# Stand-alone semaphore waits in the router pass (sync-engine stores, reloads and weight stores; vector-engine normalisation, top-8 and key building)

A Trainium2 kernel in raw Bass, reviewed for correctness before it was run.

## The reference

~~~python
import numpy as np
import jax
import jax.numpy as jnp
def _softmax(x, axis=-1):
    return jax.nn.softmax(x, axis=axis)
def _gelu(x):
    return jax.nn.gelu(x, approximate=True)
def _silu(x):
    return jax.nn.silu(x)
def _sigmoid(x):
    return jax.nn.sigmoid(x)
def _layernorm(x, axis=-1, eps=1e-05):
    m = jnp.mean(x, axis=axis, keepdims=True)
    v = jnp.var(x, axis=axis, keepdims=True)
    return (x - m) / jnp.sqrt(v + eps)
def _scatter_add(tgt, idx, src, axis=0):
    return tgt.at[idx].add(src)
def _segment_sum(src, seg, n):
    return jax.ops.segment_sum(src, seg, n)
kernel_name = 'mk_prb_d1_jaxref_r2_31404b'
def setup_inputs(seed: int=0):
    np.random.seed(seed)
    _w = jnp.asarray
    def _L0_attn_setup():
        import jax, jax.numpy as jnp
        import numpy as np
        D_MODEL = 1024
        NHEAD = 16
        LN_EPS = 1e-05
        key = jax.random.key(seed)
        ks = jax.random.split(key, 6)
        scale = 1.0 / np.sqrt(D_MODEL)
        return {'x': jax.random.normal(ks[0], (4, 2048, D_MODEL), dtype=jnp.float32), 'Wq': jax.random.normal(ks[1], (D_MODEL, D_MODEL), dtype=jnp.float32) * scale, 'Wv': jax.random.normal(ks[2], (D_MODEL, D_MODEL), dtype=jnp.float32) * scale, 'Wg': jax.random.normal(ks[3], (D_MODEL, D_MODEL), dtype=jnp.float32) * scale, 'Wo': jax.random.normal(ks[4], (D_MODEL, D_MODEL), dtype=jnp.float32) * scale, 'beta': jnp.full((NHEAD,), -0.2, dtype=jnp.float32), 'ln_g': jnp.ones((D_MODEL,), dtype=jnp.float32), 'ln_b': jnp.zeros((D_MODEL,), dtype=jnp.float32)}
    _L0_attn_in = _L0_attn_setup()
    def _L0_ffn_setup():
        import jax, jax.numpy as jnp
        import numpy as np
        B, S, D = (1, 512, 1024)
        E, K, F = (64, 8, 384)
        C = 128
        def _moe(x, router_w, w1, v1, w2):
            T = x.shape[0]
            logits = x @ router_w.T
            probs = jax.nn.softmax(logits, axis=-1)
            wts, idx = jax.lax.top_k(probs, K)
            wts = wts / jnp.sum(wts, axis=-1, keepdims=True)
            R = T * K
            e_flat = idx.reshape(-1)
            tok = jnp.arange(R) // K
            order = jnp.argsort(e_flat)
            e_s, tok_s = (e_flat[order], tok[order])
            w_s = wts.reshape(-1)[order]
            counts = jnp.bincount(e_flat, length=E)
            starts = jnp.cumsum(counts) - counts
            pos = jnp.arange(R) - starts[e_s]
            valid = pos < C
            pos_c = jnp.minimum(pos, C - 1)
            xg = jnp.zeros((E, C, D), x.dtype).at[e_s, pos_c].add(jnp.where(valid[:, None], x[tok_s], 0.0))
            h = jax.nn.silu(jnp.einsum('ecd,efd->ecf', xg, w1)) * jnp.einsum('ecd,efd->ecf', xg, v1)
            y = jnp.einsum('ecf,efd->ecd', h, w2)
            yr = y[e_s, pos_c] * jnp.where(valid, w_s, 0.0)[:, None]
            return jnp.zeros((T, D), x.dtype).at[tok_s].add(yr)
        key = jax.random.key(seed)
        k0, k1, k2, k3, k4 = jax.random.split(key, 5)
        return {'hidden_states': jax.random.normal(k0, (B, S, D), jnp.float32), 'router_w': jax.random.normal(k1, (E, D), jnp.float32) * 0.02, 'w1': jax.random.normal(k2, (E, F, D), jnp.float32) * 0.02, 'v1': jax.random.normal(k3, (E, F, D), jnp.float32) * 0.02, 'w2': jax.random.normal(k4, (E, F, D), jnp.float32) * 0.02}
    _L0_ffn_in = _L0_ffn_setup()
    _d = {'L0_attn_x': _L0_attn_in['x'], 'L0_attn_Wq': _L0_attn_in['Wq'], 'L0_attn_Wv': _L0_attn_in['Wv'], 'L0_attn_Wg': _L0_attn_in['Wg'], 'L0_attn_Wo': _L0_attn_in['Wo'], 'L0_attn_beta': _L0_attn_in['beta'], 'L0_attn_ln_g': _L0_attn_in['ln_g'], 'L0_attn_ln_b': _L0_attn_in['ln_b'], 'L0_ffn_router_w': _L0_ffn_in['router_w'], 'L0_ffn_w1': _L0_ffn_in['w1'], 'L0_ffn_v1': _L0_ffn_in['v1'], 'L0_ffn_w2': _L0_ffn_in['w2']}
    _x0 = _d['L0_attn_x']
    _d['L0_attn_x'] = jax.random.normal(jax.random.fold_in(jax.random.key(seed), 1), (4, 1024, 1024), dtype=_x0.dtype)
    del _x0
    return _d
def reference(L0_attn_x, L0_attn_Wq, L0_attn_Wv, L0_attn_Wg, L0_attn_Wo, L0_attn_beta, L0_attn_ln_g, L0_attn_ln_b, L0_ffn_router_w, L0_ffn_w1, L0_ffn_v1, L0_ffn_w2):
    def _L0_attn_ref(x, Wq, Wv, Wg, Wo, beta, ln_g, ln_b):
        import jax, jax.numpy as jnp
        import numpy as np
        D_MODEL = 1024
        NHEAD = 16
        LN_EPS = 1e-05
        B, S, D = x.shape
        H = NHEAD
        Dh = D // H
        q = (x @ Wq).reshape(B, S, H, Dh)
        v = (x @ Wv).reshape(B, S, H, Dh)
        lam = jax.nn.sigmoid(beta)[None, :, None]
        v_t = jnp.moveaxis(v, 1, 0)
        def step(prev, vt):
            new = lam * prev + vt
            return (new, new)
        _, rest = jax.lax.scan(step, v_t[0], v_t[1:])
        states = jnp.concatenate([v_t[:1], rest], axis=0)
        states = jnp.moveaxis(states, 0, 1)
        y = (q * states).reshape(B, S, D)
        mu = jnp.mean(y, axis=-1, keepdims=True)
        var = jnp.var(y, axis=-1, keepdims=True)
        y = (y - mu) * jax.lax.rsqrt(var + LN_EPS) * ln_g + ln_b
        gate = jax.nn.silu(x @ Wg)
        y = y * gate
        return y @ Wo
    def _L0_ffn_ref(hidden_states, router_w, w1, v1, w2):
        import jax, jax.numpy as jnp
        import numpy as np
        B, S, D = (1, 512, 1024)
        E, K, F = (64, 8, 384)
        C = 128
        def _moe(x, router_w, w1, v1, w2):
            T = x.shape[0]
            logits = x @ router_w.T
            probs = jax.nn.softmax(logits, axis=-1)
            wts, idx = jax.lax.top_k(probs, K)
            wts = wts / jnp.sum(wts, axis=-1, keepdims=True)
            R = T * K
            e_flat = idx.reshape(-1)
            tok = jnp.arange(R) // K
            order = jnp.argsort(e_flat)
            e_s, tok_s = (e_flat[order], tok[order])
            w_s = wts.reshape(-1)[order]
            counts = jnp.bincount(e_flat, length=E)
            starts = jnp.cumsum(counts) - counts
            pos = jnp.arange(R) - starts[e_s]
            valid = pos < C
            pos_c = jnp.minimum(pos, C - 1)
            xg = jnp.zeros((E, C, D), x.dtype).at[e_s, pos_c].add(jnp.where(valid[:, None], x[tok_s], 0.0))
            h = jax.nn.silu(jnp.einsum('ecd,efd->ecf', xg, w1)) * jnp.einsum('ecd,efd->ecf', xg, v1)
            y = jnp.einsum('ecf,efd->ecd', h, w2)
            yr = y[e_s, pos_c] * jnp.where(valid, w_s, 0.0)[:, None]
            return jnp.zeros((T, D), x.dtype).at[tok_s].add(yr)
        b, s, d = hidden_states.shape
        x = hidden_states.transpose(1, 0, 2).reshape(s * b, d)
        out = _moe(x, router_w, w1, v1, w2)
        return out.reshape(s, b, d).transpose(1, 0, 2)
    x = L0_attn_x
    xn = _layernorm(x, axis=-1)
    x = x + _L0_attn_ref(xn, L0_attn_Wq, L0_attn_Wv, L0_attn_Wg, L0_attn_Wo, L0_attn_beta, L0_attn_ln_g, L0_attn_ln_b) + _L0_ffn_ref(xn, L0_ffn_router_w, L0_ffn_w1, L0_ffn_v1, L0_ffn_w2)
    return x
_drawn_inputs = setup_inputs
def setup_inputs(seed=0):
    import zlib
    import numpy as np
    out = dict(_drawn_inputs(seed))
    spreads = {'L0_attn_beta': (-0.20000000298023224, 0.6),
     'L0_attn_ln_g': (1.0, 0.2),
     'L0_attn_ln_b': (0.0, 0.1)}
    factors = {'L0_ffn_router_w': 3.898, 'L0_ffn_w1': 3.554, 'L0_ffn_v1': 3.427, 'L0_ffn_w2': 3.444}
    for name, (base, spread) in spreads.items():
        noise = np.random.default_rng([zlib.crc32(name.encode()), seed]).standard_normal(out[name].shape)
        drawn = base * np.exp(spread * noise) if base else spread * noise
        out[name] = jnp.asarray(drawn.astype(out[name].dtype))
    for name, factor in factors.items():
        out[name] = (out[name] * factor).astype(out[name].dtype)
    return out
~~~

## The kernel before

This version passed the check below.

Parts that the change does not touch are left out, as marked.

~~~python
from contextlib import ExitStack
import numpy as np
import concourse.bass as bass
from concourse import mybir
F32 = mybir.dt.float32
F32R = mybir.dt.float32r
I32 = mybir.dt.int32
ALU = mybir.AluOpType
ACT = mybir.ActivationFunctionType
AX_X = mybir.AxisListType.X
P = 128
TB = 512
NT = TB // P
SLOTS = 128
TOPK = 8
SEL = 64
EPB = 9
PIECES = 6
NEG = -3.0e38
EPS = 1e-5
def build(nc, x, proj_w, ew, router, lam_in, g_in, b_in, out, batches, seq, experts):
    D = x.shape[1]
    KC = D // P
    FF = ew.shape[3] * 4 // (KC * 2)
    FC = FF // P
    NTOK = batches * seq
    NB = NTOK // TB
    assert seq == 2 * TB and KC == 8 and experts == (NB - 1) * EPB + 1 and experts <= SEL
    PW = ew.shape[3]
    PK = KC // 4
    assert PW == PK * 2 * FF == FC * (D // 2)
    XW = D + SEL
    HT = 2 * TB * batches
    NPJ = 4 * KC
    RN = 1.0 / D
    ctx = ExitStack()
    with ctx:
        sem_of = {}
        def sem(name):
            sem_of[name] = ctx.enter_context(nc.semaphore(name))
# ... lines 41 to 43 left out
        slab = ctx.enter_context(nc.sbuf_tensor("slab", [P, slab_bytes // 4], F32))
# ... lines 45 to 129 left out
        psX = ctx.enter_context(nc.psum_tensor("psX", [P, 2, TB], F32))
        psH = ctx.enter_context(nc.psum_tensor("psH", [P, 2, TB], F32))
        psY = ctx.enter_context(nc.psum_tensor("psY", [P, 2, TB], F32))
        psA = ctx.enter_context(nc.psum_tensor("psA", [P, 2, TB], F32))
        chunks = lambda ps: ps[:, :, :].rearrange("p a (b c) -> p (a b) c", c=P)
        scratch = nc.dram_tensor("xn_scratch", (NTOK, XW), F32).ap()
# ... lines 136 to 138 left out
        s_lam = sem("s_lam")
        s_rhi, s_rlo = sem("s_rhi"), sem("s_rlo")
        s_xld = [sem(f"s_xld{u}") for u in range(8)]
        s_xst = [sem(f"s_xst{u}") for u in range(8)]
        s_wst = sem("s_wst")
        s_wtf = sem("s_wtf")
        s_x0 = sem("s_x0")
        s_bn = sem("s_bn")
        s_rs = sem("s_rs")
        s_xn = sem("s_xn")
        s_pT = sem("s_pT")
        s_phi, s_plo = sem("s_phi"), sem("s_plo")
        s_rt = sem("s_rt")
        s_lgT = sem("s_lgT")
        s_lt = sem("s_lt")
        s_shf = sem("s_shf")
        s_ex = sem("s_ex")
        s_tk = sem("s_tk")
        s_mk = sem("s_mk")
        s_wm = sem("s_wm")
        s_mT = sem("s_mT")
        s_key = sem("s_key")
        s_ext = sem("s_ext")
        s_l1 = sem("s_l1")
        s_l2 = sem("s_l2")
        s_mrg = sem("s_mrg")
        s_lf = sem("s_lf")
        s_lfT = sem("s_lfT")
        s_ix = sem("s_ix")
        s_pw = [sem(f"s_pw{u}") for u in range(2)]
        s_pwhi, s_pwlo = sem("s_pwhi"), sem("s_pwlo")
        s_pj = sem("s_pj")
        s_vq = sem("s_vq")
        s_go = sem("s_go")
        s_car = sem("s_car")
        s_st0 = sem("s_st0")
        s_sq = sem("s_sq")
        s_sum0 = sem("s_sum0")
        s_sum = sem("s_sum")
        s_smm = sem("s_smm")
        s_col = sem("s_col")
        s_rsy = sem("s_rsy")
        s_dg = sem("s_dg")
        s_bc = sem("s_bc")
        s_z = sem("s_z")
        s_zhi, s_zlo = sem("s_zhi"), sem("s_zlo")
        s_oT = sem("s_oT")
        s_oTT = sem("s_oTT")
        s_ot = sem("s_ot")
        s_acc = sem("s_acc")
        s_otf = sem("s_otf")
        s_xnl = sem("s_xnl")
        s_xT = sem("s_xT")
        s_xhi, s_xlo = sem("s_xhi"), sem("s_xlo")
        s_ew = [sem(f"s_ew{u}") for u in range(3)]
        s_ewhi, s_ewlo = sem("s_ewhi"), sem("s_ewlo")
        s_ewu = sem("s_ewu")
        s_gi = sem("s_gi")
        s_g = sem("s_g")
        s_w = sem("s_w")
        s_gT = sem("s_gT")
        s_ghi, s_glo = sem("s_ghi"), sem("s_glo")
        s_si = sem("s_si")
        s_hh = sem("s_hh")
        s_hT = sem("s_hT")
        s_hhi, s_hlo = sem("s_hhi"), sem("s_hlo")
        s_ys = sem("s_ys")
        s_sci = sem("s_sci")
        s_sc = sem("s_sc")
        s_ysf = sem("s_ysf")
        s_passed = sem("s_passed")
        N_PAR = 4
        TKS = 7
        def n1(j, mm, a):
            return NPJ * j + 6 * mm + a
        def half1(j, mm, a):
            return (NPJ // 2) * j + 3 * mm + a // 2
        def n2(j, mm, w):
            return NPJ * j + 3 * KC + 2 * mm + w
        def half2(j, mm):
            return (NPJ // 2) * j + 3 * KC // 2 + mm
        def phases(eng, block):
            block(0, None, False)
            with eng.Fori(1, NB - 1) as j:
                block(j, EPB * (j - 1), False)
            block(NB - 1, EPB * (NB - 2), True)
        def each_qvg(eng, body):
            with eng.Fori(0, KC // 2) as mm:
                body(mm)
        def each_out(eng, last, body):
            if last:
                with eng.Fori(0, KC // 2 - 2) as mm:
                    body(mm, True, True)
                body(KC // 2 - 2, False, True)
                body(KC // 2 - 1, False, False)
            else:
                with eng.Fori(0, KC // 2) as mm:
                    body(mm, True, True)
        def row_of(pp, h, s):
            return (NB - 1 - h) * TB + s * P - pp * (2 * TB)
        def wait_alone(eng, semaphore, value):
            eng.wait_ge(semaphore, value)
            eng.sem_inc(s_passed, 1)
        block = ctx.enter_context(nc.Block())
        @block.sync
        def _(sp):
            sp.sem_inc(s_xT, 1)
            sp.sem_inc(s_wtf, 2)
            sp.dma_start(lam[:, :], lam_in).then_inc(s_par, 16)
            sp.dma_start(ln_g[:, :], g_in).then_inc(s_par, 16)
            sp.dma_start(ln_b[:, :], b_in).then_inc(s_par, 16)
            sp.dma_start(r_raw[:, :, :], router).then_inc(s_par, 16)
            def load_x(row, u):
                sp.dma_start(xt[:, u, :], x[bass.ds(row, P), :]).then_inc(s_xld[u], 16)
            for u in range(8):
                load_x(row_of(0, u // NT, u % NT), u)
            def router_pair(pp, more):
                def store(h):
                    for s in range(NT):
                        u = NT * h + s
                        sp.wait_ge(s_xn, 8 * pp + u + 1)
                        sp.dma_start(scratch[bass.ds(row_of(pp, h, s), P), 0:D],
                                     xt[:, u, :]).then_inc(s_xst[u], 16)
                def reload(h):
                    for s in range(NT):
                        u = NT * h + s
                        sp.wait_ge(s_xst[u], 16 * (pp + 1))
                        sp.wait_ge(s_pT, 8 * pp + u + 1)
                        load_x(row_of(pp + 1, h, s), u)
                def store_w(h):
                    sp.wait_ge(s_wm, 2 * pp + h + 1)
                    for s in range(NT):
                        sp.dma_start(scratch[bass.ds(row_of(pp, h, s), P), D:XW],
                                     wt[:, h, s, :]).then_inc(s_wst, 16)
                    sp.wait_ge(s_wst, 16 * NT * (2 * pp + h + 1))
                    sp.sem_inc(s_wtf, 1)
                store(0)
                store(1)
                if more:
                    reload(0)
                store_w(0)
                if more:
                    reload(1)
                store_w(1)
            def load_proj(slot, row, n_prev=None):
                if n_prev is not None:
                    sp.wait_ge(s_pwlo, n_prev)
                sp.dma_start(pw_raw[:, slot, :, :].rearrange("p k c -> p (k c)"),
                             proj_w[row, :, :]).then_inc(s_pw[slot], 16)
            def load_piece(e, c, n_prev=None):
                if n_prev is not None:
                    sp.wait_ge(s_ewlo, n_prev)
                sp.dma_start(ew_raw[:, c % 3, :], ew[e, c, :, :]).then_inc(s_ew[c % 3], 16)
            def pieces(e, nxt, first):
                for c in range(3):
                    if first and nxt:
                        load_piece(e + 1, c, PIECES * e + 3 + c + 1)
                    if not first:
                        load_piece(e + 1, 3 + c, PIECES * (e + 1) + c + 1)
            with sp.Fori(0, NB // 2 - 1) as pp:
                router_pair(pp, True)
            router_pair(NB // 2 - 1, False)
            for u in range(8):
                sp.wait_ge(s_xst[u], 16 * (NB // 2))
            load_proj(0, 0)
            load_proj(1, 1)
            for b in range(NB):
                sp.dma_start(out[b * TB:(b + 1) * TB, :], x[b * TB:(b + 1) * TB, :]).then_inc(s_x0, 16)
            load_proj(0, 2, 1)
            load_proj(1, 3, 2)
            def run(j, e0, last):
                with_e = e0 is not None
                def qvg(mm):
                    e = None if not with_e else e0 + mm
                    if with_e:
                        load_piece(e + 1, 0, PIECES * e + 4)
                        load_piece(e + 1, 1, PIECES * e + 5)
                        load_piece(e + 1, 2, PIECES * e + 6)
                        load_piece(e + 1, 3, PIECES * e + 7)
                    for a in range(2, 6):
                        load_proj(a % 2, 6 * mm + a + 2, n1(j, mm, a) + 1)
                    if with_e:
                        load_piece(e + 1, 4, PIECES * e + 8)
                        load_piece(e + 1, 5, PIECES * e + 9)
                    for a in range(6, 8):
                        load_proj(a % 2, 6 * mm + a + 2, n1(j, mm, a) + 1)
                each_qvg(sp, qvg)
                if with_e:
                    pieces(e0 + 4, True, True)
                    pieces(e0 + 4, True, False)
                else:
                    sp.wait_ge(s_l1, SLOTS // 8)
                    sp.dma_start(l2[:, SLOTS:2 * SLOTS], l1[SEL:2 * SEL, :]).then_inc(s_l2, 16)
                def outp(mm, loads, splits):
                    if not last:
                        sp.wait_ge(s_xT, 4 * j + mm + 1)
                        sp.dma_start(xn[:, :], scratch[bass.ds((j + 1) * TB + mm * P, P), 0:D]
                                     ).then_inc(s_xnl, 16)
                    if with_e:
                        e = e0 + 5 + mm
                        pieces(e, True, True)
                        pieces(e, True, False)
                    for w in range(2, 4):
                        if loads:
                            load_proj(w % 2, 3 * KC + 2 * mm + w + 2, n2(j, mm, w) + 1)
                each_out(sp, last, outp)
                if not with_e:
                    sp.wait_ge(s_ix, 5)
                    for c in range(3):
                        load_piece(0, c)
                    for c in range(3):
                        load_piece(0, 3 + c, c + 1)
            phases(sp, run)
        @block.gpsimd
        def _(pool):
            pool.sem_inc(s_sum, 1)
            pool.sem_inc(s_otf, 1)
            pool.sem_inc(s_ysf, 1)
            pool.memset(ident[:, :], 0.0).then_inc(s_const, 1)
            for h in range(2):
                pool.wait_ge(s_const, h + 1)
                pool.iota(key_iota[h * SEL:(h + 1) * SEL, :], pattern=[[-1, HT // 2]],
                          base=HT - h * (HT // 2), channel_multiplier=0).then_inc(s_const, 1)
            pool.wait_ge(s_const, 3)
            pool.affine_select(out=ident[:, :], in_=ident[:, :], compare_op=ALU.not_equal, fill=1.0, base=0,
                               pattern=[[-1, P]], channel_multiplier=1).then_inc(s_const, 1)
            pool.wait_ge(s_const, 4)
            pool.tensor_copy(key_base[:, :], key_iota[:, :]).then_inc(s_const, 1)
            pool.wait_ge(s_vconst, 1)
            with pool.Fori(0, NB) as qq:
                pool.wait_ge(s_bn, 3 * qq + 3)
                pool.tensor_tensor(rs[:, :], ve[:, :], half[:, 0:NT], ALU.pow).then_inc(s_rs, 1)
            def gather(e):
                pool.tensor_copy(g_idx[:, :], idx[:, bass.ds(e, 1)]).then_inc(s_gi, 1)
                wait_alone(pool, s_gi, e + 1)
                pool.indirect_dma_start(xg[:, :], None, scratch,
                                        bass.IndirectOffsetOnAxis(ap=g_idx[:, 0:1], axis=0)
                                        ).then_inc(s_g, 16)
            def gather_next(e):
                pool.wait_ge(s_gT, e + 1)
                pool.wait_ge(s_w, e + 1)
                gather(e + 1)
            def scatter(e):
                pool.tensor_copy(s_idx[:, :], idx[:, bass.ds(e, 1)]).then_inc(s_sci, 1)
                pool.wait_ge(s_sci, e + 1)
                wait_alone(pool, s_ys, e + 1)
                pool.indirect_dma_start(out, bass.IndirectOffsetOnAxis(ap=s_idx[:, 0:1], axis=0),
                                        ys[:, :], None, compute_op=ALU.add).then_inc(s_sc, 16)
                pool.wait_ge(s_sc, 16 * (e + 1))
                pool.sem_inc(s_ysf, 1)
            def add_sums(j, mm, h):
# ... lines 390 to 444 left out
        def _(act):
# ... lines 446 to 450 left out
            def router_block(pp, h):
                q = 2 * pp + h
                dst = (z_hi, xT_hi)[h]
                for s in range(NT):
                    act.wait_ge(s_pT, NT * q + s + 1)
                    act.activation(dst[:, :, s * P:(s + 1) * P], chunks((psX, psH)[s % 2]),
                                   ACT.Copy).then_inc(s_phi, 1)
# ... lines 458 to 490 left out
                wait_alone(act, s_g, 16 * (e + 1))
                act.activation(w_tab[:, bass.ds(e, 1)], xg[:, bass.ds(e + D, 1)], ACT.Copy).then_inc(s_w, 1)
                act.wait_ge(s_gT, e + 1)
                act.activation(gT_hi[:, :, :], chunks(psX), ACT.Copy).then_inc(s_ghi, 1)
            def square(j, mm, h):
                act.wait_ge(s_vq, 16 * j + 4 * mm + 2 * h + 3)
                act.wait_ge(s_sum, KC * j + 2 * mm + h + 1)
                act.activation(sq[:, :], yb[:, 2 * mm + h, :], ACT.Square).then_inc(s_sq, 1)
            def gate(j, mm, h):
                act.wait_ge(s_pj, n1(j, mm, 3 * h + 2) + 1)
                act.activation(gb[:, 2 * mm + h, :], psA[:, h, :], ACT.Silu).then_inc(s_go, 1)
            def z_his(j, m0):
                with act.Fori(m0, m0 + KC // 2) as m:
                    act.wait_ge(s_z, 3 * KC * j + 3 * m + 3)
                    act.activation(z_hi[:, m, :], yb[:, m, :], ACT.Copy).then_inc(s_zhi, 1)
            def out_copy(j, mm, w):
                act.wait_ge(s_pj, n2(j, mm, w) + 1)
                act.activation(oT[:, :], psA[:, w, :], ACT.Copy).then_inc(s_go, 1)
            for n in range(2):
                proj_hi(n, n, 0, None)
            def run(j, e0, last):
                with_e = e0 is not None
                def qvg(mm):
                    e = None if not with_e else e0 + mm
                    S = lambda a: proj_hi(None, a % 2, half1(j, mm, a), n1(j, mm, a) - 1)
                    if with_e:
                        for c in (3, 4, 5):
                            piece_hi(e, c)
                        silu_h(e)
                        piece_hi(e + 1, 0)
                    S(2)
                    S(3)
                    if with_e:
                        hT_hi_of(e)
                    square(j, mm, 0)
                    gate(j, mm, 0)
                    S(4)
                    if with_e:
                        y_out(e)
                        piece_hi(e + 1, 1)
                        piece_hi(e + 1, 2)
                        gT_hi_of(e + 1)
                    S(5)
                    S(6)
                    square(j, mm, 1)
                    gate(j, mm, 1)
                    S(7)
                each_qvg(act, qvg)
                if with_e:
                    e = e0 + 4
                    for c in (3, 4, 5):
                        piece_hi(e, c)
                    silu_h(e)
                    hT_hi_of(e)
                z_his(j, 0)
                if with_e:
                    y_out(e)
                    for c in range(3):
                        piece_hi(e + 1, c)
                    gT_hi_of(e + 1)
                z_his(j, KC // 2)
                def outp(mm, loads, splits):
                    if with_e:
                        e = e0 + 5 + mm
                        for c in (3, 4, 5):
                            piece_hi(e, c)
                        silu_h(e)
                        piece_hi(e + 1, 0)
                    out_copy(j, mm, 0)
                    if with_e:
                        hT_hi_of(e)
                    if not last:
                        act.wait_ge(s_xT, 4 * j + mm + 2)
                        act.activation(xT_hi[:, :, bass.ds(mm * P, P)], chunks(psH), ACT.Copy).then_inc(s_xhi, 1)
                    if splits:
                        proj_hi(None, 0, half2(j, mm + 1), n2(j, mm, 2) - 1)
                    if with_e:
                        y_out(e)
                        piece_hi(e + 1, 1)
                        piece_hi(e + 1, 2)
                        gT_hi_of(e + 1)
                    out_copy(j, mm, 1)
                    if splits:
                        proj_hi(None, 1, half2(j, mm + 1), n2(j, mm, 3) - 1)
                each_out(act, last, outp)
                if not with_e:
                    for c in range(3):
                        piece_hi(0, c, used=False)
                    gT_hi_of(0)
            phases(act, run)
            e = experts - 1
            for c in (3, 4, 5):
                piece_hi(e, c)
            silu_h(e)
            hT_hi_of(e)
            y_out(e)
        @block.vector
        def _(dve):
            dve.sem_inc(s_vq, 1)
            dve.memset(r_hi[:, :, :].bitcast(F32), 0.0)
            dve.memset(r_lo[:, :, :].bitcast(F32), 0.0)
            dve.memset(carry[:, :], 0.0).then_inc(s_car, 1)
            dve.memset(idx[:, :], 0)
            dve.memset(ones[:, :], 1.0)
            dve.memset(half[:, :], -0.5)
            dve.memset(wt[:, :, :, :], 0.0)
            for b in range(NB):
                dve.memset(keep[:, b:b + 1], float(b % 2))
            dve.memset(mk[:, :, :], 0.0).then_inc(s_vconst, 1)
            dve.wait_ge(s_vconst, 1)
            dve.wait_ge(s_rhi, 1)
            dve.tensor_tensor(r_lo[:, :, 0:SEL], r_raw[:, :, :], r_hi[:, :, 0:SEL].bitcast(F32),
                              ALU.subtract).then_inc(s_rlo, 1)
            def norm_block(pp, h):
                q = 2 * pp + h
                for s in range(NT):
                    dve.wait_ge(s_xld[NT * h + s], 16 * (pp + 1))
                    for i in range(2):
                        o = dve.bn_stats(bn[:, h, s, i, :], xt[:, NT * h + s, i * TB:(i + 1) * TB])
                o.then_inc(s_bn, 1)
                dve.wait_ge(s_bn, 3 * q + 1)
                for s in range(NT):
                    o = dve.bn_aggr(mv[:, h, s, :], bn[:, h, s, :, :].rearrange("p a b -> p (a b)"))
                o.then_inc(s_bn, 1)
                dve.wait_ge(s_bn, 3 * q + 2)
                dve.tensor_scalar(ve[:, :], mv[:, h, :, 1], EPS, None, ALU.add).then_inc(s_bn, 1)
                dve.wait_ge(s_rs, q + 1)
                for s in range(NT):
                    u = NT * h + s
                    dve.tensor_scalar(xt[:, u, :], xt[:, u, :], mv[:, h, s, 0:1], rs[:, s:s + 1],
                                      ALU.subtract, ALU.mult).then_inc(s_xn, 1)
            def lows(pp, h):
                dst, hi = ((z_lo, z_hi), (xT_lo, xT_hi))[h]
                for s in range(NT):
                    dve.wait_ge(s_phi, NT * (2 * pp + h) + s + 1)
                    c = slice(s * P, (s + 1) * P)
                    dve.tensor_tensor(dst[:, :, c], chunks((psX, psH)[s % 2]), hi[:, :, c].bitcast(F32),
                                      ALU.subtract).then_inc(s_plo, 1)
            def top8_of(pp, h):
                q = 2 * pp + h
                E = experts
                own = lambda i: dve.wait_ge(s_tk, TKS * q + i)
                dve.wait_ge(s_lt, q + 1)
                dve.tensor_copy(lg[:, :, :], psA[:, 1, 0:NT * SEL].rearrange("p (s e) -> p s e", e=SEL)
                                ).then_inc(s_tk, 1)
                own(1)
                for s in range(NT):
                    o = dve.max(m8[:, s, :], lg[:, s, 0:E])
                o.then_inc(s_tk, 1)
                own(2)
                dve.tensor_tensor(shf[:, :, :], lg[:, :, :], m8[:, :, 0:1].to_broadcast([P, NT, SEL]),
                                  ALU.subtract).then_inc(s_shf, 1)
                for s in range(NT):
                    o = dve.match_replace(rep[:, s, 0:E], m8[:, s, :], lg[:, s, 0:E], NEG)
                o.then_inc(s_tk, 1)
                own(3)
                m = mk[:, :, (1 - h) * SEL:(1 - h) * SEL + E]
                dve.tensor_scalar(m, rep[:, :, 0:E], NEG, None, ALU.is_equal).then_inc(s_tk, 1)
                own(4)
                dve.wait_ge(s_ex, q + 1)
                w = wt[:, h, :, 0:E]
                dve.wait_ge(s_wtf, q + 1)
                dve.tensor_tensor(w, ex[:, :, 0:E], m, ALU.mult).then_inc(s_tk, 1)
                own(5)
                dve.tensor_reduce(sm[:, 0, :], w, AX_X, ALU.add).then_inc(s_tk, 1)
                own(6)
                dve.reciprocal(sm[:, 1, :], sm[:, 0, :]).then_inc(s_tk, 1)
                own(7)
                dve.tensor_tensor(w, w, sm[:, 1, :].unsqueeze(2).to_broadcast([P, NT, E]),
                                  ALU.mult).then_inc(s_wm, 1)
            def keys_of(pp):
                dve.wait_ge(s_mT, pp + 1)
                b = batches - 1 - pp
                view = lambda t: t[:, :].rearrange("p (s b) -> p s b", b=batches)[:, :, bass.ds(b, 1)]
                dve.scalar_tensor_tensor(view(keys), psY[:, 0, :].unsqueeze(2), float(HT), view(key_base),
                                         ALU.mult, ALU.add).then_inc(s_key, 1)
            def pair(pp, more):
                lows(pp, 0)
                norm_block(pp, 1)
                top8_of(pp, 0)
                lows(pp, 1)
                if more:
                    norm_block(pp + 1, 0)
                top8_of(pp, 1)
                keys_of(pp)
            dve.wait_ge(s_const, 5)
            norm_block(0, 0)
            with dve.Fori(0, NB // 2 - 1) as pp:
                pair(pp, True)
            pair(NB // 2 - 1, False)
            def extract(src, into, n, steps, copied):
                dve.max(top8[0:src.shape[0], :], src).then_inc(steps, 1)
                dve.wait_ge(steps, 2 * n + 1)
                dve.tensor_copy(into[:, bass.ds(n * 8, 8)], top8[0:src.shape[0], :]).then_inc(copied, 1)
                dve.match_replace(src, top8[0:src.shape[0], :], src, -1.0).then_inc(steps, 1)
                wait_alone(dve, steps, 2 * n + 2)
            def proj_lo(n, slot):
                dve.wait_ge(s_pwhi, n + 1)
                dve.tensor_tensor(pw_lo[:, slot, :, :], pw_raw[:, slot, :, :], pw_hi[:, slot, :, :].bitcast(F32),
                                  ALU.subtract).then_inc(s_pwlo, 1)
            def piece_lo(e, c):
                dve.wait_ge(s_ewhi, PIECES * e + c + 1)
                dve.tensor_tensor(ew_lo[:, c % 3, :], ew_raw[:, c % 3, :], ew_hi[:, c % 3, :].bitcast(F32),
                                  ALU.subtract).then_inc(s_ewlo, 1)
            def hidden(e):
                dve.wait_ge(s_si, e + 1)
                dve.tensor_tensor(hh[:, :], psH[:, 1, 0:FF], sh[:, :], ALU.mult).then_inc(s_hh, 1)
            def hT_lo_of(e):
                dve.wait_ge(s_hhi, e + 1)
                dve.tensor_tensor(hT_lo[:, :, :].rearrange("p f c -> p (f c)"), psX[:, 0, 0:FF],
                                  hT_hi[:, :, :].rearrange("p f c -> p (f c)").bitcast(F32),
                                  ALU.subtract).then_inc(s_hlo, 1)
            def gT_lo_of(e):
                dve.wait_ge(s_ghi, e + 1)
                dve.tensor_tensor(gT_lo[:, :, :], chunks(psX), gT_hi[:, :, :].bitcast(F32),
                                  ALU.subtract).then_inc(s_glo, 1)
            def scan(j, mm, h):
                m = 2 * mm + h
                dve.wait_ge(s_pj, n1(j, mm, 3 * h) + 1)
                dve.tensor_tensor_scan(st[:, :], lam[:, bass.ds(m, 1)].to_broadcast([P, TB]), psA[:, h, :],
                                       start[:, bass.ds(m, 1)], ALU.mult, ALU.add).then_inc(s_vq, 1)
            def times_q(j, mm, h):
                m = 2 * mm + h
                dve.wait_ge(s_pj, n1(j, mm, 3 * h + 1) + 1)
                dve.wait_ge(s_vq, 16 * j + 4 * mm + 2 * h + 2)
                dve.tensor_tensor(yb[:, m, :], psA[:, 1 - h, :], st[:, :], ALU.mult).then_inc(s_vq, 1)
                dve.tensor_copy(carry[:, bass.ds(m, 1)], st[:, TB - 1:TB]).then_inc(s_car, 1)
            def z_of(j, m0):
                with dve.Fori(m0, m0 + KC // 2) as m:
                    own = lambda i: dve.wait_ge(s_z, 3 * KC * j + 3 * m + i)
                    dve.tensor_tensor(yb[:, m, :], yb[:, m, :], psA[:, 0, :], ALU.subtract).then_inc(s_z, 1)
                    own(1)
                    dve.scalar_tensor_tensor(yb[:, m, :], yb[:, m, :], ln_g[:, bass.ds(m, 1)], psA[:, 1, :],
                                             ALU.mult, ALU.mult).then_inc(s_z, 1)
                    own(2)
                    dve.scalar_tensor_tensor(yb[:, m, :], yb[:, m, :], ln_b[:, bass.ds(m, 1)], gb[:, m, :],
                                             ALU.add, ALU.mult).then_inc(s_z, 1)
            def token_stats(j):
                own = lambda i: dve.wait_ge(s_col, 4 * j + i)
                dve.wait_ge(s_smm, j + 1)
                dve.tensor_scalar(col[:, 0:2, :], psA[:, 0, 0:2 * NT].rearrange("p (i t) -> p i t", t=NT),
                                  RN, None, ALU.mult).then_inc(s_col, 1)
                own(1)
                dve.tensor_tensor(col[:, 2, :], col[:, 0, :], col[:, 0, :], ALU.mult).then_inc(s_col, 1)
                own(2)
                dve.tensor_tensor(col[:, 3, :], col[:, 1, :], col[:, 2, :], ALU.subtract).then_inc(s_col, 1)
                own(3)
                dve.tensor_scalar(col[:, 4, :], col[:, 3, :], 0.0, EPS, ALU.max, ALU.add).then_inc(s_col, 1)
                eye = ident[:, :].unsqueeze(1).to_broadcast([P, NT, P])
                dve.tensor_tensor(dg_mu[:, :, :], eye, col[:, 0, :].unsqueeze(2).to_broadcast([P, NT, P]),
                                  ALU.mult)
                dve.wait_ge(s_rsy, j + 1)
                dve.tensor_tensor(dg_rs[:, :, :], eye, col[:, 5, :].unsqueeze(2).to_broadcast([P, NT, P]),
                                  ALU.mult).then_inc(s_dg, 1)
                dve.wait_ge(s_bc, j + 1)
                wait_alone(dve, s_go, 16 * j + 8 + 2)
            def out_rows(j, mm, w):
                i = KC * j + 2 * mm + w
                dve.wait_ge(s_oTT, i + 1)
                if w == 0:
                    dve.wait_ge(s_otf, 4 * j + mm + 1)
                src = (psX[:, 1, :], psY[:, 0, :])[w].rearrange("p (t c) -> p t c", c=P)
                dve.tensor_copy(ot[:, :, w * P:(w + 1) * P], src).then_inc(s_ot, 1)
            for n in range(2):
                proj_lo(n, n)
            def run(j, e0, last):
                with_e = e0 is not None
                dve.wait_ge(s_car, KC * j + 1)
                dve.tensor_scalar(start[:, :], carry[:, :], keep[:, bass.ds(j, 1)], None,
                                  ALU.mult).then_inc(s_st0, 1)
                wait_alone(dve, s_st0, j + 1)
                if not with_e:
                    dve.wait_ge(s_key, NB // 2)
                    dve.wait_ge(s_lam, 1)
                def qvg(mm):
                    e = None if not with_e else e0 + mm
                    S = lambda a: proj_lo(n1(j, mm, a), a % 2)
                    def round_(r):
                        if not with_e:
                            extract(keys[:, :], l1, 4 * mm + r, s_ext, s_l1)
                    if with_e:
                        for c in (3, 4, 5):
                            piece_lo(e, c)
                        hidden(e)
                        piece_lo(e + 1, 0)
                    round_(0)
                    scan(j, mm, 0)
                    S(2)
                    round_(1)
                    times_q(j, mm, 0)
                    S(3)
                    if with_e:
# ... lines 783 to 843 left out
                if not with_e:
                    own = lambda i: dve.wait_ge(s_ix, i)
                    dve.wait_ge(s_lfT, 1)
                    dve.tensor_scalar(ka[:, :], psX[:, 0, 0:SEL], -1.0, float(2 * HT), ALU.mult,
                                      ALU.add).then_inc(s_ix, 1)
                    own(1)
                    dve.tensor_scalar(kb[:, :], ka[:, :], batches - 1, seq.bit_length() - 1, ALU.bitwise_and,
                                      ALU.logical_shift_left).then_inc(s_ix, 1)
                    own(2)
                    dve.tensor_scalar(kc[:, :], ka[:, :], HT - 1, batches.bit_length() - 1, ALU.bitwise_and,
                                      ALU.logical_shift_right).then_inc(s_ix, 1)
                    own(3)
                    dve.tensor_tensor(idx[:, 0:experts], kb[:, 0:experts], kc[:, 0:experts],
                                      ALU.add).then_inc(s_ix, 2)
# ... lines 858 to 867 left out
        def _(pe):
# ... lines 869 to 875 left out
            def router_block(pp, h):
                q = 2 * pp + h
                hi, lo = ((z_hi, z_lo), (xT_hi, xT_lo))[h]
                for s in range(NT):
                    pe.wait_ge(s_xn, NT * q + s + 1)
                    if s >= 2:
                        pe.wait_ge(s_plo, NT * q + s - 1)
                    bank = (psX, psH)[s % 2]
                    for k in range(KC):
                        o = pe.transpose(bank[:, k // 4, (k % 4) * P:(k % 4 + 1) * P],
                                         xt[:, NT * h + s, k * P:(k + 1) * P], ident[:, :])
                    o.then_inc(s_pT, 1)
                pe.wait_ge(s_plo, NT * q + NT)
                for k in range(KC):
# ... lines 890 to 897 left out
            with pe.Fori(0, NB // 2) as pp:
                router_block(pp, 0)
                router_block(pp, 1)
                pe.wait_ge(s_tk, TKS * (2 * pp + 1) + 4)
                for s in range(NT):
                    o = pe.transpose(psY[:, 0, s * P:(s + 1) * P], mk[:, s, :], ident[:, :])
                o.then_inc(s_mT, 1)
            def proj(n, bank, slot, hi, lo):
                pe.wait_ge(s_pwlo, n + 1)
# ... lines 907 to 1040 left out
def kernel(L0_attn_x, L0_attn_Wq, L0_attn_Wv, L0_attn_Wg, L0_attn_Wo, L0_attn_beta, L0_attn_ln_g,
# ... lines 1042 to 1044 left out
    B, S, D = L0_attn_x.shape
    E, F, _ = L0_ffn_w1.shape
    K, H = D // P, L0_attn_beta.shape[0]
    NB = B * S // TB
# ... lines 1049 to 1065 left out
    aps = {n: nc.dram_tensor(n + "_dram", a.shape, F32, kind="ExternalInput").ap() for n, a in arrays.items()}
    out = nc.dram_tensor("out_dram", (B * S, D), F32, kind="ExternalOutput").ap()
# ... lines 1068 to 1072 left out
~~~

## The change

The change gives several waits of the router pass their own sequencer step. Each `wait_ge` becomes `wait_alone`, which waits and then adds one to `s_passed`, so the wait is carried by that increment and not by the DMA or vector instruction behind it. Semaphores, thresholds and instruction order stay as they were. The helper is already used for the gather, the scatter, the extraction and the token statistics.

~~~diff
--- before.py
+++ after.py
@@ -255,19 +255,19 @@
             def router_pair(pp, more):
                 def store(h):
                     for s in range(NT):
                         u = NT * h + s
-                        sp.wait_ge(s_xn, 8 * pp + u + 1)
+                        wait_alone(sp, s_xn, 8 * pp + u + 1)
                         sp.dma_start(scratch[bass.ds(row_of(pp, h, s), P), 0:D],
                                      xt[:, u, :]).then_inc(s_xst[u], 16)
                 def reload(h):
                     for s in range(NT):
                         u = NT * h + s
                         sp.wait_ge(s_xst[u], 16 * (pp + 1))
-                        sp.wait_ge(s_pT, 8 * pp + u + 1)
+                        wait_alone(sp, s_pT, 8 * pp + u + 1)
                         load_x(row_of(pp + 1, h, s), u)
                 def store_w(h):
-                    sp.wait_ge(s_wm, 2 * pp + h + 1)
+                    wait_alone(sp, s_wm, 2 * pp + h + 1)
                     for s in range(NT):
                         sp.dma_start(scratch[bass.ds(row_of(pp, h, s), P), D:XW],
                                      wt[:, h, s, :]).then_inc(s_wst, 16)
                     sp.wait_ge(s_wst, 16 * NT * (2 * pp + h + 1))
@@ -607,9 +607,9 @@
                     dve.wait_ge(s_xld[NT * h + s], 16 * (pp + 1))
                     for i in range(2):
                         o = dve.bn_stats(bn[:, h, s, i, :], xt[:, NT * h + s, i * TB:(i + 1) * TB])
                 o.then_inc(s_bn, 1)
-                dve.wait_ge(s_bn, 3 * q + 1)
+                wait_alone(dve, s_bn, 3 * q + 1)
                 for s in range(NT):
                     o = dve.bn_aggr(mv[:, h, s, :], bn[:, h, s, :, :].rearrange("p a b -> p (a b)"))
                 o.then_inc(s_bn, 1)
                 dve.wait_ge(s_bn, 3 * q + 2)
@@ -632,9 +632,9 @@
                 own = lambda i: dve.wait_ge(s_tk, TKS * q + i)
                 dve.wait_ge(s_lt, q + 1)
                 dve.tensor_copy(lg[:, :, :], psA[:, 1, 0:NT * SEL].rearrange("p (s e) -> p s e", e=SEL)
                                 ).then_inc(s_tk, 1)
-                own(1)
+                wait_alone(dve, s_tk, TKS * q + 1)
                 for s in range(NT):
                     o = dve.max(m8[:, s, :], lg[:, s, 0:E])
                 o.then_inc(s_tk, 1)
                 own(2)
@@ -658,9 +658,9 @@
                 own(7)
                 dve.tensor_tensor(w, w, sm[:, 1, :].unsqueeze(2).to_broadcast([P, NT, E]),
                                   ALU.mult).then_inc(s_wm, 1)
             def keys_of(pp):
-                dve.wait_ge(s_mT, pp + 1)
+                wait_alone(dve, s_mT, pp + 1)
                 b = batches - 1 - pp
                 view = lambda t: t[:, :].rearrange("p (s b) -> p s b", b=batches)[:, :, bass.ds(b, 1)]
                 dve.scalar_tensor_tensor(view(keys), psY[:, 0, :].unsqueeze(2), float(HT), view(key_base),
                                          ALU.mult, ALU.add).then_inc(s_key, 1)
~~~

## The check

The check is the build for the chip, then a run in the instruction-level simulator with its race detector on. The run must end, and the outputs must be finite and agree with the reference within bounds. The ways it can end:

A. it passes
B. a data race: two accesses to the same memory (SBUF, PSUM or DRAM) that nothing orders, a PSUM bank conflict among them
C. a semaphore race: a wait that different increments can meet, or an increment or clear that is not ordered with a wait and can change what the wait sees
D. deadlock or hang: instructions wait on each other for ever, whether the build finds the cycle, the simulator stops, or the run times out
E. NaN or inf turns up in an output or on the way
F. wrong values: finite, but they differ from the reference by more than the check allows
G. a read of memory that was never written or still holds another tile's data, or an access out of bounds
H. the build refuses the kernel: no space, an operand or instruction that the hardware rules do not allow, or a check of the builder such as low-precision accumulation
I. the chip stops the program with an error

## The review, before the run

**What changes.** `wait_alone` is `eng.wait_ge(semaphore, value)` followed by `eng.sem_inc(s_passed, 1)`. Each replaced wait keeps its semaphore and threshold and stands at the same point of the same in-order stream. No wait is removed, moved or lowered. The risks are therefore the extra increments, the detached wait, and any limit on the sync engine.

**`s_passed`.** GpSimd, ScalarE and VectorE already add to it in the passing version, and the sync engine now joins them. No shown line waits on it, so increments from several unordered engines cannot meet a wait.
- Visible total before: 3 × 64 for the experts (gather, scatter, `s_g`), 32 if both extractions run 16 rounds, and 16 from `s_st0` and `s_go`. That is about 240.
- Added: 32 stores, 24 reloads (three pairs with `more`), 8 `store_w`, 8 `s_bn`, 8 `s_tk` and 4 `s_mT`, which is 84.
- The result is about 324. `s_g` and `s_sc` already reach 16 × 64 = 1024 in the passing version, so the range is no issue.

**Thresholds, with NB = 8 and pp = 0..3.**
- `s_xn`: `norm_block` adds one per tile in the order q = 0, 1, 2, and so on. The store waits for `8 * pp + u + 1`, at most 32, and 32 increments come.
- `s_pT`: PE adds one per tile, 8 per pair. The reload waits for `8 * pp + u + 1`, at most 24.
- `s_wm`: one per `top8_of`. The wait `2 * pp + h + 1` ends at 8 of 8.
- `s_bn`: three increments per block (last `bn_stats`, last `bn_aggr`, `ve`). `3 * q + 1` is met by the block's last `bn_stats`.
- `s_tk`: copy, max, match_replace, is_equal, mult, reduce and reciprocal give 7, which equals `TKS`. `TKS * q + 1` is the same value as `own(1)`.
- `s_mT`: one per pair, and the wait is for `pp + 1`.

**Does the following instruction stay ordered?** The wait blocks the engine's own stream, so a later DMA or vector instruction cannot be dispatched before it. The kernel already relies on this. `wait_alone(act, s_g, 16 * (e + 1))` is the only wait between the gather and the activation that reads `xg`. `wait_alone(pool, s_ys, e + 1)` guards a DMA that reads `ys`. Where four instructions follow one wait (`bn_aggr`, `dve.max`, the four DMAs of `store_w`), all four sit behind the barrier.

**Buffers in flight.**
- `xt[:, u, :]` is refilled only after `sp.wait_ge(s_xst[u], 16 * (pp + 1))` and the `s_pT` wait. Both remain, in the same order. The shape "plain wait, then `wait_alone`" already exists in `scatter` and in `token_stats`.
- `wt` is still released through `s_wtf` after the full `s_wst` count.
- `m8`, `mv` and `keys` keep their producers and their waits. PSUM reads of `psA[:, 1]` still follow `s_lt`, and `psY[:, 0]` is still read after `s_mT`.

**Deadlock.** An attached wait already held the in-order stream at the same point. The increment itself needs nothing from another engine, so the wait graph has no new edge.

**Build.** Thresholds that depend on a loop register already go through `wait_alone` (`16 * j + 8 + 2`, `e + 1`). The sync engine already executes `sp.sem_inc(s_wtf, 1)` inside this same `Fori`. DMAs with no attached wait also exist, such as the first `load_x` calls. The closure sees `wait_alone` and `s_passed`, both defined before the blocks.

**Numerics, shapes and initialisation.** No operand, dtype, slice or arithmetic changes.

**Least trusted place.** The reload deserves the least trust. Two register-valued waits now precede a sequencer increment on the sync engine, and the x load behind them overwrites `xt`. Stream order still closes it. A smaller doubt is a wait on `s_passed` in an omitted part, but a counter shared by several unordered engines could hardly serve one.

Chances: A 92%, B 2%, C 2%, D 1%, E 0.3%, F 0.7%, G 0.5%, H 1%, I 0.5%.

Forecast: A

## The result

The version passed the check.

## Which parts matter

Each of these was run through the same check:

- the change without its part at lines 259 to 259 (from `sp.wait_ge(s_xn, 8 * pp + u + 1)`) of the kernel before: passed the check
- the change without its part at lines 266 to 269 (from `sp.wait_ge(s_pT, 8 * pp + u + 1)`) of the kernel before: passed the check
- the change without its part at lines 611 to 611 (from `dve.wait_ge(s_bn, 3 * q + 1)`) of the kernel before: passed the check

## Why

The change alters how a wait is carried, not what is waited for. `wait_alone` runs `eng.wait_ge(semaphore, value)` and then `eng.sem_inc(s_passed, 1)`. All six replaced waits keep their semaphore, threshold and place in one in-order engine stream. The instruction that used to follow the wait now follows the wait and the increment.

**`xt` reload.** The load overwrites `xt[:, u, :]`, which the store DMA and PE's transposes read. `sp.wait_ge(s_xst[u], 16 * (pp + 1))` orders it after the store. `wait_alone(sp, s_pT, 8 * pp + u + 1)` orders it after the transposes. In `reload(1)`, moving the second wait below `load_x` would let the DMA overwrite a tile that PE is still reading; `reload(0)` already stands behind the `s_xn` waits of `store(1)`, which VectorE meets only after `lows(pp, 0)` and so after those transposes.

**`wt` store.** `wait_alone(sp, s_wm, 2 * pp + h + 1)` stands ahead of all four DMAs. The slot is freed by `sp.sem_inc(s_wtf, 1)`, after the full `s_wst` count. `s_wtf` starts at 2 and VectorE waits for `q + 1`. Had the helper counted on `s_wtf`, a slot could have been freed before its store had finished reading.

**`s_bn` and `s_tk`.** A block adds three to `s_bn`, and `top8_of` adds seven to `s_tk`, which equals `TKS`. A helper that incremented the semaphore it waits on would break both. After `3 * q + 1` the count would already be at least `3 * q + 2`, so the wait for the last `bn_aggr` would pass at once. The `s_tk` count per block would be eight against a stride of seven. The separate counter `s_passed` avoids this.

**`mk`, `psY` and `keys`.** `wait_alone(dve, s_mT, pp + 1)` guards the read of `psY[:, 0, :]`. It also stands before the next pair's writes of `mk`, so PE has finished reading `mk`. In the other direction, PE transposes `mk` into `psY` again only after `pe.wait_ge(s_tk, TKS * (2 * pp + 1) + 4)`. In the next pair that count comes from an instruction behind `keys_of` on VectorE. Dropping the `s_mT` wait would expose the read of `psY[:, 0, :]`. The writes of `mk` would still be ordered: `lows` of the next pair waits for `s_phi`, which ScalarE adds after an `s_pT` that PE raises behind its transposes of `mk`.

**`s_passed`.** Several engines add to it in no fixed order. That is harmless as long as nothing waits on it, and no printed line does. A wait on it could be met by different increments, which is a semaphore race.

**Deadlock.** An attached wait already blocked the same stream at the same point. The increment needs nothing from another engine, so no new edge enters the wait graph.

**What the runs decide.** The version before passed with all six waits plain, and the version after passed with all six alone. Three mixed versions passed as well: one with `s_xn` plain, one with lines 266 to 269 plain (the `s_pT` and `s_wm` waits), and one with the `s_bn` wait plain. For those four waits, then, either form is accepted.

**What they do not settle.** The `s_tk` and `s_mT` waits were not put back on their own (not run). The runs do not show that any of the six had to stand alone, and they give no timing. The slips named above are worked out from the code (not run).

## On a chip

The simulator pass does not show what the extra sequencer steps cost in time on a chip, and nothing shown measures it. The Trainium skill's page "PSUM — Partial Sum Buffer" says that an increment carried by a sequencer-only instruction does not signal that earlier engine work is complete, so an increment of `s_passed` does not show that work its engine issued earlier, and did not wait for, is complete; in the printed code nothing waits on it.

## The review in hindsight

The forecast was right. The deciding step was "No wait is removed, moved or lowered", backed by counts for each semaphore (32 for `s_xn`, 24 for `s_pT`, seven per block for `s_tk`) and by the remark that no shown line waits on `s_passed`. Those counts agree with the printed code.

One check was half done. Under "Buffers in flight" the review says that "`m8`, `mv` and `keys` keep their producers and their waits" and that `psY[:, 0]` is read after `s_mT`. It does not ask what lets `mk` and `psY` be written again in the next pair. The `s_mT` wait covers `mk`, and PE's wait for `TKS * (2 * pp + 1) + 4` covers `psY`. Both hold, so the gap did not affect the result.

## What to carry to other kernels

When a wait is detached from the instruction behind it, check that semaphore, threshold and stream position are unchanged, and that the added increment goes to a counter nobody waits on. A helper that increments the semaphore it waits on shifts every later threshold, so compare increments per trip with the stride in the waits. Ask of each moved wait which later overwrites it also protects, not only the next read.
